# Reworked tail of the last GRU step: last state update split into kept and moved parts summed in PSUM, and the previous slot's output added per quarter during the step

A Trainium2 kernel in raw Bass, reviewed for correctness before it was run.

## The reference

~~~python
import numpy as np
import jax
import jax.numpy as jnp
def _softmax(x, axis=-1):
    return jax.nn.softmax(x, axis=axis)
def _gelu(x):
    return jax.nn.gelu(x, approximate=True)
def _silu(x):
    return jax.nn.silu(x)
def _sigmoid(x):
    return jax.nn.sigmoid(x)
def _layernorm(x, axis=-1, eps=1e-5):
    m = jnp.mean(x, axis=axis, keepdims=True)
    v = jnp.var(x, axis=axis, keepdims=True)
    return (x - m) / jnp.sqrt(v + eps)
def _scatter_add(tgt, idx, src, axis=0):
    return tgt.at[idx].add(src)
def _segment_sum(src, seg, n):
    return jax.ops.segment_sum(src, seg, n)
kernel_name = 'mk_adj_preln_d2_adj_128_8f1b4a'
def setup_inputs(seed: int = 0):
    np.random.seed(seed)
    _w = jnp.asarray
    def _rec_inputs():
        import jax
        import jax.numpy as jnp
        _gk = jax.random.key(seed)
        x = 7.22e-05 + 1 * jax.random.normal(jax.random.fold_in(_gk, 1), (16, 1024, 128), jnp.float32)
        _a = jax.random.bernoulli(jax.random.fold_in(_gk, 2), 0.015625, (1024, 1024))
        _a = jnp.logical_or(_a, jnp.eye(1024, dtype=bool))
        _af = _a.astype(jnp.float32)
        _af = _af * jax.random.uniform(jax.random.fold_in(_gk, 3), (1024, 1024), jnp.float32, 0.05, 1)
        adj = _af
        return x, adj
    x, adj = _rec_inputs()
    def _L0_gnn_setup():
        import jax, jax.numpy as jnp
        import numpy as np
        B, N, C_IN, C_OUT = (8, 8192, 128, 128)
        key = jax.random.key(seed)
        k1, k2, k3, k4 = jax.random.split(key, 4)
        stdv = 1.0 / np.sqrt(C_OUT)
        X = jax.random.normal(k1, (B, N, C_IN), dtype=jnp.float32)
        adj = jax.random.uniform(k2, (N, N), dtype=jnp.float32)
        weight = jax.random.uniform(k3, (C_IN, C_OUT), minval=-stdv, maxval=stdv, dtype=jnp.float32)
        bias = jax.random.uniform(k4, (C_OUT,), minval=-stdv, maxval=stdv, dtype=jnp.float32)
        return {'X': X, 'adj': adj, 'weight': weight, 'bias': bias}
    _L0_gnn_all = _L0_gnn_setup()
    _L0_gnn_in = {k: v for k, v in _L0_gnn_all.items() if k in ('weight', 'bias', )}
    del _L0_gnn_all
    def _L1_gnn_setup():
        import jax, jax.numpy as jnp
        import numpy as np
        B, N, D = (32, 1024, 128)
        TIME_STEP = 5
        key = jax.random.key(seed)
        ks = jax.random.split(key, 12)
        s2 = 1.0 / np.sqrt(2 * D)
        s1 = 1.0 / np.sqrt(D)
        return {'input': jax.random.normal(ks[0], (B, N, D), jnp.float32), 'in_matrix': jax.random.uniform(ks[1], (N, N), jnp.float32), 'out_matrix': jax.random.uniform(ks[2], (N, N), jnp.float32), 'w3_w': jax.random.normal(ks[3], (D, 2 * D), jnp.float32) * s2, 'w3_b': jnp.zeros((D,), jnp.float32), 'u3_w': jax.random.normal(ks[4], (D, D), jnp.float32) * s1, 'u3_b': jnp.zeros((D,), jnp.float32), 'w4_w': jax.random.normal(ks[5], (D, 2 * D), jnp.float32) * s2, 'w4_b': jnp.zeros((D,), jnp.float32), 'w5_w': jax.random.normal(ks[6], (D, 2 * D), jnp.float32) * s2, 'w5_b': jnp.zeros((D,), jnp.float32), 'u5_w': jax.random.normal(ks[7], (D, D), jnp.float32) * s1, 'u5_b': jnp.zeros((D,), jnp.float32), 'time_step': TIME_STEP}
    _L1_gnn_all = _L1_gnn_setup()
    _L1_gnn_in = {k: v for k, v in _L1_gnn_all.items() if k in ('w3_w', 'w3_b', 'u3_w', 'u3_b', 'w4_w', 'w4_b', 'w5_w', 'w5_b', 'u5_w', 'u5_b', )}
    del _L1_gnn_all
    return {
        "x": x,
        "adj": adj,
        "L0_gnn_weight": _L0_gnn_in["weight"],
        "L0_gnn_bias": _L0_gnn_in["bias"],
        "L1_gnn_w3_w": _L1_gnn_in["w3_w"],
        "L1_gnn_w3_b": _L1_gnn_in["w3_b"],
        "L1_gnn_u3_w": _L1_gnn_in["u3_w"],
        "L1_gnn_u3_b": _L1_gnn_in["u3_b"],
        "L1_gnn_w4_w": _L1_gnn_in["w4_w"],
        "L1_gnn_w4_b": _L1_gnn_in["w4_b"],
        "L1_gnn_w5_w": _L1_gnn_in["w5_w"],
        "L1_gnn_w5_b": _L1_gnn_in["w5_b"],
        "L1_gnn_u5_w": _L1_gnn_in["u5_w"],
        "L1_gnn_u5_b": _L1_gnn_in["u5_b"],
    }
def reference(x, adj, L0_gnn_weight, L0_gnn_bias, L1_gnn_w3_w, L1_gnn_w3_b, L1_gnn_u3_w, L1_gnn_u3_b, L1_gnn_w4_w, L1_gnn_w4_b, L1_gnn_w5_w, L1_gnn_w5_b, L1_gnn_u5_w, L1_gnn_u5_b):
    import jax
    import jax.numpy as jnp
    def _L0_gnn_ref(X, adj, weight, bias):
        import jax, jax.numpy as jnp
        import numpy as np
        B, N, C_IN, C_OUT = (8, 8192, 128, 128)
        support = jnp.einsum('bnc,co->bno', X, weight)
        out = jnp.einsum('nm,bmo->bno', adj, support)
        return out + bias
    def _L1_gnn_ref(input, in_matrix, out_matrix, w3_w, w3_b, u3_w, u3_b, w4_w, w4_b, w5_w, w5_b, u5_w, u5_b, time_step):
        import jax, jax.numpy as jnp
        import numpy as np
        B, N, D = (32, 1024, 128)
        TIME_STEP = 5
        def step(h, _):
            m_in = jnp.einsum('nm,bmd->bnd', in_matrix, h)
            m_out = jnp.einsum('nm,bmd->bnd', out_matrix, h)
            av = jnp.concatenate([m_in, m_out], axis=-1)
            u3 = h @ u3_w.T + u3_b
            z = jax.nn.sigmoid(av @ w3_w.T + w3_b + u3)
            r = jax.nn.sigmoid(av @ w4_w.T + w4_b + u3)
            hv = jnp.tanh(av @ w5_w.T + w5_b + (r * h @ u5_w.T + u5_b))
            h = (1.0 - z) * h + z * hv
            return (h, None)
        h, _ = jax.lax.scan(step, input, None, length=time_step)
        return h
    h = jnp.maximum(_layernorm(x, axis=-1), 0.0)
    x = x + _L0_gnn_ref(h, adj, L0_gnn_weight, L0_gnn_bias)
    h = jnp.maximum(_layernorm(x, axis=-1), 0.0)
    x = x + _L1_gnn_ref(h, adj, adj, L1_gnn_w3_w, L1_gnn_w3_b, L1_gnn_u3_w, L1_gnn_u3_b, L1_gnn_w4_w, L1_gnn_w4_b, L1_gnn_w5_w, L1_gnn_w5_b, L1_gnn_u5_w, L1_gnn_u5_b, 5)
    return x
_drawn_inputs = setup_inputs
def setup_inputs(seed=0):
    import zlib
    import numpy as np
    out = dict(_drawn_inputs(seed))
    spreads = {'L1_gnn_w3_b': (0.0, 0.1),
     'L1_gnn_u3_b': (0.0, 0.1),
     'L1_gnn_w4_b': (0.0, 0.8),
     'L1_gnn_w5_b': (0.0, 0.1),
     'L1_gnn_u5_b': (0.0, 0.1)}
    factors = {}
    for name, (base, spread) in spreads.items():
        noise = np.random.default_rng([zlib.crc32(name.encode()), seed]).standard_normal(out[name].shape)
        drawn = base * np.exp(spread * noise) if base else spread * noise
        out[name] = jnp.asarray(drawn.astype(out[name].dtype))
    for name, factor in factors.items():
        out[name] = (out[name] * factor).astype(out[name].dtype)
    return out
~~~

## The kernel before

This version passed the check below.

Parts that the change does not touch are left out, as marked.

~~~python
import concourse.bass as bass
from concourse import mybir
from contextlib import ExitStack
def gnn_kernel(nc, x, adj, w0, b0, w3, b3, u3, c3, w4, b4, w5, b5, u5, c5, out):
    F32 = mybir.dt.float32
    F16 = mybir.dt.float16
    I32 = mybir.dt.int32
    ACT = mybir.ActivationFunctionType
    ALU = mybir.AluOpType
    BATCHES, NODES, D = x.shape
    P = 128
    BLOCKS = NODES // P
    HALF = NODES // 2
    HB = BLOCKS // 2
    GROUPS = BATCHES // 4
    STEPS = 5
    END = STEPS - 1
    ROUNDS = 2 + 2 * STEPS
    EPS = 1e-5
    K_A0, K_S1, K_S2, K_A1, K_S3, K_B1, K_S4 = range(7)
    KS = 7
    STEP_ORDER = (K_A0, K_S1, K_S2, K_A1, K_S3, K_B1, K_S4)
    LAYER_ORDER = (K_A0, K_S1, K_S2, K_S3, K_A1, K_B1, K_S4)
    K_Y12 = KS
    DIRECT = ((0, K_A0, K_A1), (2, K_A0, K_A1), (3, K_Y12, K_S4), (1, K_Y12, K_S4))
    DIRECT_RANK = {0: 0, 2: 1, 3: 2, 1: 3}
    PLACE = {K_A0: 0, K_A1: 1, K_B1: 3, K_S2: 4, K_S4: 5, K_S3: 6, K_S1: 7}
    QUARTERS = (0, 3, 2, 1)
    POS = {0: 0, 3: 1, 2: 2, 1: 3}
    SIDES = (slice(0, 4, 3), slice(1, 3))
    SCALE16 = 1024.0
    TOP_EXP = 12
    M_SCALE = 2.0 ** -21
    M_EXP = 10 - 21
    EXP_UNIT = float(1 << 23)
    LEAST_EXP = 37.0
    NEWTON_STEPS = 3
    MOMENT_OPS = 6 + 4 * NEWTON_STEPS
    RSQRT_GUESS = float(0x5F3759DF)
# ... lines 40 to 43 left out
    with ctx:
        def sb(name, shape, dt=F32):
            return ctx.enter_context(nc.sbuf_tensor(name, shape, dt))
        def two(name, shape, dt=F32):
            return [sb(f"{name}_{s}", shape, dt) for s in range(2)]
        def bank(name):
            return ctx.enter_context(nc.psum_tensor(name, [P, HALF], F32))
        def sem(name):
            return ctx.enter_context(nc.semaphore(name))
        t_hi = sb("t_hi", [P, KS, HB, HALF], F16)
        t_lo = sb("t_lo", [P, KS, HB, HALF], F16)
        area = sb("area", [P, 4, 4, HALF])
        adj_in = area[:, :, :, :].rearrange("p a q n -> p (a q n)").rearrange("p (b m) -> p b m", b=BLOCKS)
        h = [area[:, 0, :, :], area[:, 1, :, :]]
        z = area[:, 2, :, :]
        state_sum = z
        ident = sb("ident", [P, P])
        ones = sb("ones", [P, P])
        block_max = sb("block_max", [P, BLOCKS])
        tops = sb("tops", [P, 2])
        top_diag = sb("top_diag", [P, 2, P])
        top = sb("top", [P, 2])
        top_exp = sb("top_exp", [P, 2], I32)
        top_scale = sb("top_scale", [P, 2])
        top_inv = sb("top_inv", [P, 2])
        m_inv = sb("m_inv", [P, 1])
        l0_inv = sb("l0_inv", [P, 1])
        L0, WZR, WR, WV, UZR, UV = range(6)
        GATES, CAND = range(2)
        w_hi = sb("w_hi", [P, 6, D], F16)
        w_lo = sb("w_lo", [P, 6, D], F16)
        w_max = sb("w_max", [P, 5])
        w_exp = sb("w_exp", [P, 2], I32)
        w_scale = sb("w_scale", [P, 2])
        w_inv = sb("w_inv", [P, 2])
        BZ, BR, BV = range(3)
        bias_in = sb("bias_in", [P, 5])
# ... lines 81 to 94 left out
        END_PLACE = ((0, 1, 2, 3), (0, 4, 2, 7))
        END_PARTS = ((slice(0, 2), slice(2, 4)), (slice(0, 8, 4), slice(2, 8, 5)))
# ... lines 97 to 120 left out
        U_BANK = {0: ps_u[0], 3: ps_u[1], 2: ps_u[2], 1: ps_u[0]}
        V_BANK = {0: ps_v[0], 3: ps_v[1], 2: ps_v[0], 1: ps_v[1]}
        L_BANK = {0: ps_v[0], 3: ps_v[1], 2: ps_u[0], 1: ps_u[1]}
        END_BANK = {0: ps_u[0], 3: ps_u[1], 2: ps_u[2], 1: ps_a}
        ps_adj = ps_u + ps_v
        P_BANK = {K_A0: ps_a, K_S1: ps_c, K_S2: ps_a, K_A1: ps_b, K_S3: ps_a, K_B1: ps_a, K_S4: ps_c}
        OPENS = (K_A0, K_S1, K_A1)
# ... lines 128 to 149 left out
        t_lo_done = sem("t_lo_done")
        x_loaded = [sem(f"x_loaded{k}") for k in range(4)]
        stored = [sem(f"stored{k}") for k in range(4)]
        turn_asked = sem("turn_asked")
        turned_hi = [sem(f"turned_hi{k}") for k in range(KS)]
        turned_lo = [sem(f"turned_lo{k}") for k in range(KS)]
        end_hi_in = [sem(f"end_hi_in{k}") for k in range(2)]
        end_lo_in = [sem(f"end_lo_in{k}") for k in range(2)]
        first_in = [[sem(f"first_in{s}{k}") for k in range(2)] for s in range(2)]
        prod_done = sem("prod_done")
        r_done = sem("r_done")
        z_done = sem("z_done")
        v_done = sem("v_done")
        l0_done = sem("l0_done")
        end_done = sem("end_done")
        evac_done = sem("evac_done")
        m_hi_done = sem("m_hi_done")
        h16_hi_done = sem("h16_hi_done")
        s16_hi_done = sem("s16_hi_done")
        r_ready = sem("r_ready")
        z_ready = sem("z_ready")
        rh_hi_done = sem("rh_hi_done")
        cand_ready = sem("cand_ready")
        y_ready = [sem(f"y_ready{layer}") for layer in range(2)]
        n_hi_done = [sem(f"n_hi_done{layer}") for layer in range(2)]
        c_done = sem("c_done")
        m_lo_done = sem("m_lo_done")
        h16_lo_done = sem("h16_lo_done")
        s_done = sem("s_done")
        s16_lo_done = sem("s16_lo_done")
        rh_done = sem("rh_done")
# ... lines 181 to 193 left out
        moment_op = [sem(f"moment_op{layer}") for layer in range(2)]
        def quarter(t, q):
            return t[:, HB * q:HB * (q + 1), :]
        def flat(t):
# ... lines 198 to 202 left out
        T_ROWS = {K_A0: A11, K_A1: A12, K_Y12: A21, K_S4: A22, K_S1: A11, K_S2: t2_rows, K_S3: A21, K_B1: A12}
        T_ORDER = (K_A0, K_A1, K_Y12, K_S4, K_S1, K_S2, K_S3, K_B1)
        def t_block(half, k):
            return y12[half] if k == K_Y12 else (t_hi, t_lo)[half][:, k, :, :]
        T_RANK = {k: n for n, k in enumerate(T_ORDER)}
        T_SUMMED = {K_S1: 1, K_S2: 2, K_S3: 3, K_B1: 4}
        def all_rounds(layer, step):
            layer(0, 0)
            layer(0, 1)
            for p in range(GROUPS):
# ... lines 213 to 220 left out
                step(p, END, 1)
        def final(p):
            return p == GROUPS - 1
        def layer_before(p, t, slot):
# ... lines 225 to 231 left out
        def n_sum(p, t, slot):
            return 2 * END * p + 2 * t + slot
        def n_layer(p, slot):
            return 2 * p + slot
        def in_ny(p, slot):
# ... lines 237 to 253 left out
        def moments(e, p, layer, slot):
# ... lines 255 to 262 left out
            e.tensor_tensor(g[:, :], st[:, :, 1], st[:, :, 4], op=ALU.subtract)
            e.tensor_tensor(v[:, :], st[:, :, 2], st[:, :, 5], op=ALU.add).then_inc(op, 1)
            e.wait_ge(op, c + 1)
            e.tensor_tensor(g[:, :], g[:, :], g[:, :], op=ALU.mult)
# ... lines 267 to 306 left out
        def _(sp):
            def batches(p, slot):
                return slice(4 * p + 2 * slot, 4 * p + 2 * slot + 2)
            def load_x(p, slot):
                n = n_layer(p, slot)
                if n == 3:
                    sp.wait_ge(t_lo_done, (KS + 1) * HB)
                if n >= 4:
                    sp.wait_ge(stored[n % 4], 16 * (n // 4))
                sp.dma_start(xr[n % 4].rearrange("p (n b) d -> p n (b d)", n=2),
                             x_dram[:, batches(p, slot), :]).then_inc(x_loaded[n % 4], 16)
            def store(p, slot):
                n = n_layer(p, slot)
                sp.wait_ge(out_ready, 2 * n + 2)
                sp.dma_start(out_dram[:, batches(p, slot), :],
                             xr[n % 4].rearrange("p (n b) d -> p n (b d)", n=2)
                             ).then_inc(stored[n % 4], 16)
            def turn(p, t, slot, g):
                s, e = n_step(p, t, slot), n_sum(p, t, slot)
                if t == 0 and slot == 0:
                    for k in range(2):
                        sp.wait_ge(first_in[1][k], 4 * 16 * (p + 1))
                for k, hi_done, hi, lo_done, lo in (
                        (K_A0, (h16_hi_done, 2 * s + 1), h16_hi[slot][:, 0, :],
# ... lines 331 to 338 left out
                        (K_S4, (s16_hi_done, 2 * e + 2), s16_hi[:, 3, :], (s16_lo_done, 2 * e + 2), s16_lo[:, 3, :])):
                    sp.wait_ge(prod_done, made(g, k))
                    sp.wait_ge(*hi_done)
                    sp.dma_start_transpose(nx_hi[:, PLACE[k], :, :], hi).then_inc(turned_hi[k], 16)
                    sp.wait_ge(*lo_done)
                    sp.dma_start_transpose(nx_lo[:, PLACE[k], :, :], lo).then_inc(turned_lo[k], 16)
            def turn_end(p, slot):
                s = n_step(p, END, slot)
                if slot == 0:
                    for k in (K_S1, K_S2, K_S3, K_S4):
                        sp.wait_ge(turned_hi[k], 16 * 2 * END * (p + 1))
                        sp.wait_ge(turned_lo[k], 16 * 2 * END * (p + 1))
                else:
                    for k in range(2):
                        sp.wait_ge(first_in[0][k], 4 * 16 * (p + 2))
                for q in QUARTERS:
                    done, place = 2 * s + 1 + POS[q] // 2, END_PLACE[slot][q]
                    if slot == 1 and q != 2:
                        sp.wait_ge(prod_done, made(g_step(p + 1, 0, 0), {0: K_A0, 3: K_S1, 1: K_S2}[q]))
                    sp.wait_ge(h16_hi_done, done)
                    sp.dma_start_transpose(n16_hi[slot][:, place, :, :], h16_hi[slot][:, q, :]
                                           ).then_inc(end_hi_in[q // 2], 16)
                    sp.wait_ge(h16_lo_done, done)
                    sp.dma_start_transpose(n16_lo[slot][:, place, :, :], h16_lo[slot][:, q, :]
                                           ).then_inc(end_lo_in[q // 2], 16)
            def turn_first(p, slot):
                n = n_layer(p, slot)
                if p > 0:
                    for k in range(2):
                        sp.wait_ge(end_hi_in[k], 2 * 16 * (n - 1))
                        sp.wait_ge(end_lo_in[k], 2 * 16 * (n - 1))
                for q in range(4):
                    for done, source, dest in ((n_hi_done[1], ny_hi if in_ny(p, slot) else nx_hi, h16_hi[slot]),
                                               (n_lo_done[1], ny_lo if in_ny(p, slot) else nx_lo, h16_lo[slot])):
                        sp.wait_ge(done, 4 * n + 1 + q // 2)
                        sp.dma_start_transpose(dest[:, q, :].rearrange("p (b n) -> p b n", b=HB),
                                               flat(source[:, q, :, :])).then_inc(first_in[slot][q // 2], 16)
            load_x(0, 0)
            for b in range(BLOCKS):
                sp.dma_start(adj_in[:, b, :], adj_dram[b, :, :]).then_inc(adj_in_done[b], 16)
            load_x(0, 1)
            def layer(p, slot):
# ... lines 381 to 394 left out
                    store(p - 1, 1)
                if steps_ahead(p, t, slot, 2, 1):
                    load_x(p + 1, 1)
                if t == END and slot == 1:
                    if final(p):
                        turn_end(p, 0)
                    else:
                        turn_first(p + 1, 0)
                elif t == END:
                    turn(p, t - 1, 1, g)
                elif slot == 1:
                    turn(p, t, 0, g)
                elif t > 0:
                    turn(p, t - 1, 1, g)
            all_rounds(layer, step)
            store(GROUPS - 1, 0)
            n = n_layer(GROUPS - 1, 1)
            for q in QUARTERS:
                sp.wait_ge(out_ready, 2 * n + 1 + POS[q])
                sp.dma_start(out_dram[:, BATCHES - 2 + q // 2, (q % 2) * HB * D:(q % 2 + 1) * HB * D],
                             flat(quarter(xr[n % 4], q))).then_inc(stored[n % 4], 16)
            for k in range(4):
                sp.wait_ge(stored[k], 16 * (GROUPS // 2 + (3 if n % 4 == k else 0)))
        @block.gpsimd
        def _(pool):
            pool.memset(ones[:, :], 1.0)
            pool.memset(ident[:, :], 0.0).then_inc(ident_done, 1)
            pool.wait_ge(ident_done, 1)
            pool.affine_select(out=ident[:, :], in_=ident[:, :], compare_op=ALU.not_equal, fill=1.0, base=0,
                               pattern=[[-1, P]], channel_multiplier=1).then_inc(ident_done, 1)
            def scale_weights():
                pool.wait_ge(top_ready, 1)
                pool.wait_ge(w_maxed, 1)
                nc.gpsimd.tensor_scalar(w_max[:, 3:5], w_max[:, 3:5], 1.0 / SCALE16, None, ALU.mult)
                nc.gpsimd.tensor_scalar(w_max[:, 0:3], w_max[:, 0:3], m_inv[:, :], 1.0, ALU.mult, ALU.mult
                                        ).then_inc(w_op, 1)
                pool.wait_ge(w_op, 1)
                nc.gpsimd.tensor_scalar(w_max[:, 1:2], w_max[:, 1:2], w_max[:, 0:1], None, ALU.max)
                nc.gpsimd.tensor_scalar(w_max[:, 2:3], w_max[:, 2:3], w_max[:, 4:5], None, ALU.max
                                        ).then_inc(w_op, 1)
                pool.wait_ge(w_op, 2)
                nc.gpsimd.tensor_scalar(w_max[:, 1:2], w_max[:, 1:2], w_max[:, 3:4], None, ALU.max).then_inc(w_op, 1)
                pool.wait_ge(w_op, 3)
                nc.gpsimd.tensor_scalar(w_exp[:, :], w_max[:, 1:3].bitcast(I32), 1.0 / EXP_UNIT, LEAST_EXP,
                                        ALU.mult, ALU.max).then_inc(w_op, 1)
                pool.wait_ge(w_op, 4)
                nc.gpsimd.tensor_scalar(w_scale[:, :].bitcast(I32), w_exp[:, :], -EXP_UNIT,
                                        (254 + TOP_EXP) * EXP_UNIT, ALU.mult, ALU.add)
                nc.gpsimd.tensor_scalar(w_inv[:, :].bitcast(I32), w_exp[:, :], EXP_UNIT, -TOP_EXP * EXP_UNIT,
                                        ALU.mult, ALU.add).then_inc(w_op, 1)
                pool.wait_ge(w_op, 5)
                for w, by, also in ((WZR, GATES, m_inv[:, :]), (WR, GATES, m_inv[:, :]), (WV, CAND, m_inv[:, :]),
                                    (UZR, GATES, 1.0 / SCALE16), (UV, CAND, 1.0 / SCALE16)):
                    last = nc.gpsimd.tensor_scalar(w_raw[:, w, :], w_raw[:, w, :], w_scale[:, by:by + 1], also,
                                                   ALU.mult, ALU.mult)
                last.then_inc(w_scaled, 1)
            def bias_x(p, slot):
                n = n_layer(p, slot)
                pool.wait_ge(b0_in, 16)
                pool.wait_ge(y_ready[0], 4 * n + 4)
                pool.dma_start(xr[n % 4], b0_rows[:, :].unsqueeze(1).to_broadcast([P, 2 * BLOCKS, D]),
                               accum_op=ALU.add).then_inc(x_biased[slot], 16)
            for slot in range(2):
                moments(pool, 0, 0, slot)
            scale_weights()
            for slot in range(2):
                bias_x(0, slot)
            for p in range(1, GROUPS):
                for slot in range(2):
                    moments(pool, p, 0, slot)
                for slot in range(2):
                    bias_x(p, slot)
                for slot in range(2):
                    moments(pool, p, 1, slot)
        @block.tensor
        def _(pe):
            pe.wait_ge(ident_done, 2)
            def transpose_rows(k, js=range(HB)):
                for j in js:
                    unit = HB * T_RANK[k] + j
                    if k in T_SUMMED:
                        pe.wait_ge(t_sum_done, T_SUMMED[k])
                    else:
# ... lines 478 to 481 left out
                    for i in range(HB):
                        last = nc.tensor.transpose(ps_adj[unit % len(ps_adj)][:, i * P:(i + 1) * P],
                                                   T_ROWS[k][:, j, :, i], ident[:, :])
                    last.then_inc(adjT_done, 1)
            def transpose_weights():
                pe.wait_ge(w_scaled, 1)
                pe.wait_ge(t_lo_done, HB * (T_RANK[K_S1] + 1))
                pe.wait_ge(m_lo_done, 3)
                for k in range(1, 6):
                    last = nc.tensor.transpose((ps_v[1], ps_c)[k // 5][:, (k - 1) % 4 * D:((k - 1) % 4 + 1) * D],
                                               w_raw[:, k, :], ident[:, :])
                last.then_inc(wT_done, 1)
            def block_product(k, a_hi, a_lo, js=range(HB)):
                opens, o = k in OPENS, P_BANK[k]
# ... lines 496 to 500 left out
                if js[-1] == HB - 1:
                    last.then_inc(prod_done, 1)
            def bank_free(g, k):
                if k == K_A0 and g == 2:
                    pe.wait_ge(m_lo_done, 4 * g)
                elif k == K_A0 and g > 0:
                    pe.wait_ge(m_lo_done, 4 * (g - 1) + 1 + POS[2])
                elif k == K_S1 and g > 0:
                    pe.wait_ge(c_done, 3 * g)
# ... lines 510 to 517 left out
            def direct_product(g, q):
# ... lines 519 to 524 left out
                for half, k in enumerate(DIRECT[DIRECT_RANK[q]][1:]):
                    pe.wait_ge(t_hi_done, HB * (T_RANK[k] + 1))
                    pe.wait_ge(t_lo_done, HB * (T_RANK[k] + 1))
                    pe.wait_ge(n_hi_done[0], 4 * g + 2 * batch + 2)
                    pe.wait_ge(n_lo_done[0], 4 * g + 2 * batch + 2)
                    for j in range(HB):
                        for n, (a, b) in enumerate(((ny_hi, 0), (ny_hi, 1), (ny_lo, 0))):
                            last = nc.tensor.matmul(o[:, :], a[:, 4 * g + q - q % 2 + half, j, :],
                                                    t_block(b, k)[:, j, :], start=(half == 0 and j == 0 and n == 0),
                                                    stop=(half == 1 and j == HB - 1 and n == 2))
                last.then_inc(prod_done, KS - 3 if DIRECT_RANK[q] == 3 else 1)
            def split_count(n, k):
                return 4 * n + {K_A0: 1, K_A1: 1, K_B1: 2, K_S1: 3, K_S2: 3, K_S3: 4, K_S4: 4}[k]
# ... lines 538 to 592 left out
            def layer_out(p, slot, q):
                g, n = g_layer(p, slot), n_layer(p, slot)
                pe.wait_ge(m_hi_done, 4 * g + (DIRECT_RANK if p == 0 else POS)[q] + 1)
                pe.wait_ge(m_lo_done, 4 * g + (DIRECT_RANK if p == 0 else POS)[q] + 1)
                for k in range(HB):
                    c = slice(k * P, (k + 1) * P)
# ... lines 599 to 601 left out
                    last = nc.tensor.matmul(out_block, m_lo[:, q, c], w_hi[:, L0, :], start=False, stop=True)
                last.then_inc(l0_done, 1)
            def layer(p, slot):
                if p == 0 and slot == 0:
# ... lines 606 to 608 left out
                    nc.tensor.matmul(ps_c[:, 0:2 * P], ones[:, :], top_diag[:, :, :].rearrange("p k n -> p (k n)"),
                                     start=True, stop=True).then_inc(top_spread, 1)
                    transpose_rows(K_A1, range(1, HB))
                    direct_product(0, 0)
# ... lines 613 to 645 left out
            def step(p, t, slot):
# ... lines 647 to 651 left out
                else:
                    if s > 0:
                        pe.wait_ge(cand_ready, 4 * s)
                        pe.wait_ge(z_ready, 4 * s)
                    for q in QUARTERS[3:] if p == 0 and t == 0 else QUARTERS:
                        layer_out(*before, q)
# ... lines 658 to 666 left out
                if before is not None:
                    pe.wait_ge(x1_ready, 4 * n_layer(*before) + 4)
                if s > 0:
                    pe.wait_ge(z_ready, 4 * s)
                u_product(slot, 0)
                u_product(slot, 3)
# ... lines 673 to 677 left out
                z_product(s, 0)
                r_product(g, 2)
                z_product(s, 3)
                pe.wait_ge(z_ready, 4 * s + 1)
                u_product(slot, 1)
                r_product(g, 1)
                v_product(s, 0)
                z_product(s, 2)
                v_product(s, 3)
                z_product(s, 1)
            all_rounds(layer, step)
            s = n_step(GROUPS - 1, END, 1)
            v_product(s, 2)
            v_product(s, 1)
            pe.wait_ge(z_ready, 4 * s + 4)
            for q in QUARTERS:
                pe.wait_ge(h_ready, 2 * s + 1 + POS[q] // 2)
                for k in range(HB):
                    last = nc.tensor.transpose(END_BANK[q][:, k * P:(k + 1) * P], h[1][:, q, k * P:(k + 1) * P],
                                               ident[:, :])
                last.then_inc(end_done, 1)
        @block.scalar
        def _(act):
            act.dma_start(w_raw[:, L0, :], w0).then_inc(w0_in, 16)
            nc.scalar.preload_act_table(ACT.Sigmoid)
            act.wait_ge(adj_in_done[HB - 1], 16)
            for n, w in enumerate((w3, w4, w5)):
                act.dma_start(w_in[:, 2 * n:2 * n + 2, :], w.rearrange("o (a c) -> o a c", a=2)
                              ).then_inc(weights_in, 16)
            for k, w in ((UZR, u3), (UV, u5)):
                act.dma_start(w_raw[:, k, :], w).then_inc(weights_in, 16)
            for n, v in enumerate((b3, c3, b4, b5, c5)):
                act.dma_start(bias_in[:, n:n + 1], v.rearrange("(d a) -> d a", a=1)).then_inc(biases_in, 16)
            act.dma_start(b0_rows[:, :], b0.partition_broadcast(P)).then_inc(b0_in, 16)
            def round_rows(k, js=range(HB)):
                for j in js:
                    unit = HB * T_RANK[k] + j
# ... lines 715 to 726 left out
            def ysc_free(p, layer, slot):
                if layer == 0 and slot == 0 and p > 0:
                    act.wait_ge(n_lo_done[1], 4 * n_layer(p - 1, 1) + 4)
                elif layer == 0 and slot == 1:
                    act.wait_ge(n_lo_done[0], 4 * n_layer(p, 0) + 4)
                elif layer == 1 and slot == 0:
                    act.wait_ge(n_lo_done[0], 4 * n_layer(p, 1) + 4)
                elif layer == 1 and slot == 1:
                    act.wait_ge(n_lo_done[1], 4 * n_layer(p, 0) + 4)
            def normalise(p, layer, slot, quarters=range(4)):
                n = n_layer(p, slot)
# ... lines 738 to 741 left out
                for q in quarters:
                    for b in range(HB * q, HB * (q + 1)):
                        last = nc.scalar.activation(ysc[:, b, :], source[:, b, :], ACT.Relu,
                                                    bias=shift[slot][:, b:b + 1], scale=rstd[slot][:, b:b + 1])
                    last.then_inc(y_ready[layer], 1)
            def round_n(p, layer, slot, part):
                n, dest = n_layer(p, slot), nx_hi if layer == 1 and not in_ny(p, slot) else ny_hi
# ... lines 749 to 761 left out
            def round_h(s, slot, side):
                act.wait_ge(h_ready, 2 * s + side + 1)
                nc.scalar.activation(h16_hi[slot][:, SIDES[side], :], h[slot][:, SIDES[side], :], ACT.Copy
                                     ).then_inc(h16_hi_done, 1)
            def round_s(p, t, slot, part):
# ... lines 767 to 771 left out
                if p > 0 and t == 0 and slot == 0:
                    act.wait_ge(out_ready, 4 * p - 2)
                nc.scalar.activation(s16_hi[:, 2 * part:2 * part + 2, :], state_sum[:, 2 * part:2 * part + 2, :],
                                     ACT.Copy).then_inc(s16_hi_done, 1)
            def evacuate(g, s, n, order=STEP_ORDER):
                k, q = ((K_A0, 0), (K_S2, 1), (K_S3, 3))[n]
                act.wait_ge(prod_done, made(g, k, order))
                if s > 0:
                    act.wait_ge(h_ready, 2 * (s - 1) + 1 + POS[q] // 2)
                if g > 2:
                    act.wait_ge(m_lo_done, 4 * (g - 1) + POS[q] + 1)
                nc.scalar.activation(m_sum[:, q, :], ps_a[:, :], ACT.Copy).then_inc(evac_done, 1)
            def round_m(g, q, order=STEP_ORDER):
                if g < 2:
                    if g == 1:
                        act.wait_ge(l0_done, POS[q] + 1)
                    act.wait_ge(prod_done, made_direct(g, q))
                    source = direct_bank(g, q)[:, :]
# ... lines 790 to 970 left out
        def _(dve):
# ... lines 972 to 1114 left out
            def rest_m(g, q):
                dve.wait_ge(m_hi_done, 4 * g + (DIRECT_RANK if g < 2 else POS)[q] + 1)
                source = ps_a[:, :] if q == 2 else m_sum[:, q, :]
                if g < 2:
                    source = direct_bank(g, q)[:, :]
                nc.vector.scalar_tensor_tensor(out=m_lo[:, q, :], in0=source, scalar=M_SCALE, in1=m_hi[:, q, :],
                                               op0=ALU.mult, op1=ALU.subtract).then_inc(m_lo_done, 1)
            def new_state(s, slot, side):
                part = (slice(None), SIDES[side], slice(None))
                dve.wait_ge(cand_ready, 4 * s + 2 * side + 2)
                nc.vector.scalar_tensor_tensor(out=cand[part], in0=cand[part], scalar=SCALE16, in1=h[slot][part],
                                               op0=ALU.mult, op1=ALU.subtract).then_inc(diff_done, 1)
                dve.wait_ge(z_ready, 4 * s + 2 * side + 2)
                dve.wait_ge(diff_done, 2 * s + side + 1)
                nc.vector.tensor_mul(cand[part], cand[part], z[part]).then_inc(zdiff_done, 1)
                dve.wait_ge(zdiff_done, 2 * s + side + 1)
                nc.vector.tensor_add(h[slot][part], h[slot][part], cand[part]).then_inc(h_ready, 1)
            def rest_h16(s, slot, side):
                part = (slice(None), SIDES[side], slice(None))
                dve.wait_ge(h16_hi_done, 2 * s + side + 1)
                nc.vector.tensor_sub(h16_lo[slot][part], h[slot][part], h16_hi[slot][part]).then_inc(h16_lo_done, 1)
            def sum_state(e, s, slot, k):
                a0, a1, b0_, b1 = (h[slot][:, q, :] for q in range(4))
                s1, s2, s3, s4 = (state_sum[:, q, :] for q in range(4))
                if k == 0:
                    dve.wait_ge(h_ready, 2 * s + 2)
                    nc.vector.tensor_add(s1, b0_, b1).then_inc(s_done, 1)
                elif k == 1:
# ... lines 1143 to 1156 left out
            def times_h(s, slot, q):
                dve.wait_ge(r_ready, 4 * s + POS[q] + 1)
                nc.vector.tensor_mul(rh[:, q, :], rh[:, q, :], h[slot][:, q, :]).then_inc(rh_done, 1)
            def rest_rh(s, q):
                dve.wait_ge(rh_hi_done, 4 * s + POS[q] + 1)
                nc.vector.tensor_sub(rh_lo[:, q, :], rh[:, q, :], rh_hi[:, q, :]).then_inc(rh_lo_done, 1)
            def output(p, slot, high, batch):
                n = n_layer(p, slot)
                x1 = xr[n % 4][:, BLOCKS * batch:BLOCKS * (batch + 1), :].rearrange("p (q b) d -> p q (b d)", q=2)
                part = (n16_hi if high else n16_lo)[slot][:, END_PARTS[slot][batch], :, :].rearrange("p q b d -> p q (b d)")
                dve.wait_ge((end_hi_in if high else end_lo_in)[batch], 2 * 16 * (n + 1))
                if high:
                    dve.wait_ge(out_lo_ready, 2 * n + batch + 1)
                nc.vector.scalar_tensor_tensor(out=x1, in0=part, scalar=1.0 / SCALE16, in1=x1, op0=ALU.mult,
                                               op1=ALU.add).then_inc(out_ready if high else out_lo_ready, 1)
            def layer(p, slot):
                g = g_layer(p, slot)
                if p == 0 and slot == 0:
                    statistics0(0, 0)
                    for b in range(BLOCKS):
                        block_top(b)
                    top_factors()
                    rest_rows(K_A0)
                    rest_n(0, 0, 0, 0)
                    rest_rows(K_A1)
                    rest_n(0, 0, 0, 1)
                    statistics0(0, 1)
                    rest_rows(K_Y12)
                    sum_weights()
                    sum_biases()
                    sum_rows(K_S1)
# ... lines 1188 to 1241 left out
            def step(p, t, slot):
# ... lines 1243 to 1268 left out
                        for high in (False, True):
                            for batch in range(2):
                                output(p, 0, high, batch)
                        rest_n(p + 1, 1, 0, 1)
                    layer_sum(*before)
                    if t == 0:
                        moments(dve, 0, 1, 1)
                    if t == END and slot == 0:
                        rest_n(p + 1, 0, 1, 0)
                        rest_n(p + 1, 0, 1, 1)
                if first0 and p > 0:
                    rest_n(p, 1, 1, 0)
                elif first0:
                    first_h(0, 0)
                sum_m(g, 0)
                if steps_ahead(p, t, slot, END, 1):
                    sum_n(p + 1, 1, 0, [0])
                if sums:
                    rest_s(e, 0)
                rest_m(g, 0)
                sum_m(g, 3)
                if sums:
                    rest_s(e, 1)
                rest_m(g, 3)
                if steps_ahead(p, t, slot, END, 0):
                    sum_n(p + 1, 0, 1, [0])
                if steps_ahead(p, t, slot, END, 1):
                    sum_n(p + 1, 1, 0, [1])
                if first0 and p == 0:
                    rest_n(0, 1, 1, 0)
                if first0:
                    rest_n(p, 1, 1, 1)
                rest_m(g, 2)
                if t == 0:
                    dve.wait_ge(h_first_done, 2 * n_layer(p, slot) + 2)
                times_h(s, slot, 0)
                times_h(s, slot, 3)
                if first0:
                    sum_n(p, 1, 1, [0])
                rest_rh(s, 0)
                sum_m(g, 1)
                rest_rh(s, 3)
                rest_m(g, 1)
                if steps_ahead(p, t, slot, END, 0):
                    sum_n(p + 1, 0, 1, [1])
                if steps_ahead(p, t, slot, 3, 0):
                    rest_n(p + 1, 0, 0, 0)
                if steps_ahead(p, t, slot, 3, 1):
                    sum_n(p + 1, 0, 0, [1])
                times_h(s, slot, 2)
                if first0:
                    sum_n(p, 1, 1, [1])
                if steps_ahead(p, t, slot, END, 1):
                    rest_n(p + 1, 1, 0, 2)
                times_h(s, slot, 1)
                rest_rh(s, 2)
                rest_rh(s, 1)
                if first0:
                    rest_n(p, 1, 1, 2)
                    first_h(p, 1)
                if steps_ahead(p, t, slot, END, 1):
                    rest_n(p + 1, 1, 0, 3)
                    first_h(p + 1, 0)
                if steps_ahead(p, t, slot, 1, 1):
                    statistics0(p + 1, 0)
                if steps_ahead(p, t, slot, 2, 1):
                    statistics0(p + 1, 1)
                if steps_ahead(p, t, slot, 3, 0):
                    rest_n(p + 1, 0, 0, 1)
                    sum_n(p + 1, 0, 0, [0])
                if steps_ahead(p, t, slot, 3, 1):
                    rest_n(p + 1, 0, 0, 2)
                    rest_n(p + 1, 0, 0, 3)
                if t == END and slot == 1 and final(p):
                    for high in (False, True):
                        for batch in range(2):
                            output(p, 0, high, batch)
                if p > 0 and t in (1, 2) and slot == 0:
                    for batch in range(2):
                        output(p - 1, 1, t == 2, batch)
            dve.sem_inc(c_done, 6)
            dve.sem_inc(n_sum_done[0], 8)
            all_rounds(layer, step)
            s, n = n_step(GROUPS - 1, END, 1), n_layer(GROUPS - 1, 1)
            new_state(s, 1, 0)
            new_state(s, 1, 1)
            for q in QUARTERS:
                dve.wait_ge(end_done, POS[q] + 1)
                x1 = flat(quarter(xr[n % 4], q))
                nc.vector.scalar_tensor_tensor(out=x1, in0=END_BANK[q][:, :], scalar=1.0 / SCALE16, in1=x1,
                                               op0=ALU.mult, op1=ALU.add).then_inc(out_ready, 1)
_INS = ["x", "adj", "L0_gnn_weight", "L0_gnn_bias", "L1_gnn_w3_w", "L1_gnn_w3_b", "L1_gnn_u3_w", "L1_gnn_u3_b",
        "L1_gnn_w4_w", "L1_gnn_w4_b", "L1_gnn_w5_w", "L1_gnn_w5_b", "L1_gnn_u5_w", "L1_gnn_u5_b"]
def kernel(**inputs):
    import numpy as _np
    import concourse.bacc as _bacc
    from concourse import mybir as _mybir
    from concourse.bass_utils import run_bass_kernel_spmd as _run
    nc = _bacc.Bacc("TRN2", target_bir_lowering=False, num_devices=1)
    arrays, args = {}, []
    for name in _INS:
        a = _np.ascontiguousarray(inputs[name])
        arrays[f"in_{name}_dram"] = a
        args.append(nc.dram_tensor(f"in_{name}_dram", a.shape, _mybir.dt.from_np(a.dtype), kind="ExternalInput").ap())
    shape = inputs["x"].shape
    args.append(nc.dram_tensor("out_0_dram", shape, _mybir.dt.float32, kind="ExternalOutput").ap())
# ... lines 1375 to 1378 left out
~~~

## The change

The change shortens the end of the kernel, where the last group's second slot runs with nothing left to overlap. The final state is built from two terms, `(z - 1) * h` as soon as z is known and `1024 * cand * z` as soon as the candidate is known. Two quarters join the terms on the Vector engine, and the other two are joined in PSUM by matmuls against a negated identity and the identity. The output of the last group's first slot is moved from the end of the step into its gaps, one quarter at a time, and stored one batch at a time.

~~~diff
--- before.py
+++ after.py
@@ -61,8 +61,9 @@
         ones = sb("ones", [P, P])
         block_max = sb("block_max", [P, BLOCKS])
         tops = sb("tops", [P, 2])
         top_diag = sb("top_diag", [P, 2, P])
+        minus_ident = top_diag[:, 0, :]
         top = sb("top", [P, 2])
         top_exp = sb("top_exp", [P, 2], I32)
         top_scale = sb("top_scale", [P, 2])
         top_inv = sb("top_inv", [P, 2])
@@ -161,8 +162,13 @@
         z_done = sem("z_done")
         v_done = sem("v_done")
         l0_done = sem("l0_done")
         end_done = sem("end_done")
+        minus_done = sem("minus_done")
+        last_part_done = sem("last_part_done")
+        kept_done = sem("kept_done")
+        moved_done = sem("moved_done")
+        last_h_done = sem("last_h_done")
         evac_done = sem("evac_done")
         m_hi_done = sem("m_hi_done")
         h16_hi_done = sem("h16_hi_done")
         s16_hi_done = sem("s16_hi_done")
@@ -406,16 +412,21 @@
                     turn(p, t, 0, g)
                 elif t > 0:
                     turn(p, t - 1, 1, g)
             all_rounds(layer, step)
-            store(GROUPS - 1, 0)
+            n = n_layer(GROUPS - 1, 0)
+            for k, batch in enumerate((1, 0)):
+                sp.wait_ge(out_ready, 2 * n + 1 + k)
+                sp.dma_start(out_dram[:, BATCHES - 4 + batch, :], xr[n % 4][:, BLOCKS * batch:BLOCKS * (batch + 1), :
+                                                                            ].rearrange("p b d -> p (b d)")
+                             ).then_inc(stored[n % 4], 16)
             n = n_layer(GROUPS - 1, 1)
             for q in QUARTERS:
                 sp.wait_ge(out_ready, 2 * n + 1 + POS[q])
                 sp.dma_start(out_dram[:, BATCHES - 2 + q // 2, (q % 2) * HB * D:(q % 2 + 1) * HB * D],
                              flat(quarter(xr[n % 4], q))).then_inc(stored[n % 4], 16)
             for k in range(4):
-                sp.wait_ge(stored[k], 16 * (GROUPS // 2 + (3 if n % 4 == k else 0)))
+                sp.wait_ge(stored[k], 16 * (GROUPS // 2 + {n % 4: 3, (n - 1) % 4: 1}.get(k, 0)))
         @block.gpsimd
         def _(pool):
             pool.memset(ones[:, :], 1.0)
             pool.memset(ident[:, :], 0.0).then_inc(ident_done, 1)
@@ -458,8 +469,10 @@
                 moments(pool, 0, 0, slot)
             scale_weights()
             for slot in range(2):
                 bias_x(0, slot)
+            pool.wait_ge(top_spread, 1)
+            nc.gpsimd.tensor_scalar(minus_ident, ident[:, :], -1.0, None, ALU.mult).then_inc(minus_done, 1)
             for p in range(1, GROUPS):
                 for slot in range(2):
                     moments(pool, p, 0, slot)
                 for slot in range(2):
@@ -689,14 +702,34 @@
             s = n_step(GROUPS - 1, END, 1)
             v_product(s, 2)
             v_product(s, 1)
             pe.wait_ge(z_ready, 4 * s + 4)
-            for q in QUARTERS:
-                pe.wait_ge(h_ready, 2 * s + 1 + POS[q] // 2)
+            pe.wait_ge(minus_done, 1)
+            def turn_kept(q):
+                pe.wait_ge(kept_done, POS[q] + 1)
                 for k in range(HB):
-                    last = nc.tensor.transpose(END_BANK[q][:, k * P:(k + 1) * P], h[1][:, q, k * P:(k + 1) * P],
-                                               ident[:, :])
+                    c = slice(k * P, (k + 1) * P)
+                    nc.tensor.matmul(END_BANK[q][:, c], h[1][:, q, c], minus_ident, start=(k == 0), stop=False,
+                                     skip_group_check=(k > 0))
+            def turn_moved(q):
+                pe.wait_ge(moved_done, POS[q] + 1)
+                for k in range(HB):
+                    c = slice(k * P, (k + 1) * P)
+                    last = nc.tensor.matmul(END_BANK[q][:, c], cand[:, q, c], ident[:, :], start=False,
+                                            stop=(k == HB - 1), skip_group_check=True)
                 last.then_inc(end_done, 1)
+            def turn_state(q):
+                pe.wait_ge(last_h_done, POS[q] + 1)
+                for k in range(HB):
+                    c = slice(k * P, (k + 1) * P)
+                    last = nc.tensor.transpose(END_BANK[q][:, c], cand[:, q, c], ident[:, :])
+                last.then_inc(end_done, 1)
+            turn_state(0)
+            turn_kept(2)
+            turn_state(3)
+            turn_kept(1)
+            turn_moved(2)
+            turn_moved(1)
         @block.scalar
         def _(act):
             act.dma_start(w_raw[:, L0, :], w0).then_inc(w0_in, 16)
             nc.scalar.preload_act_table(ACT.Sigmoid)
@@ -1168,8 +1201,33 @@
                 if high:
                     dve.wait_ge(out_lo_ready, 2 * n + batch + 1)
                 nc.vector.scalar_tensor_tensor(out=x1, in0=part, scalar=1.0 / SCALE16, in1=x1, op0=ALU.mult,
                                                op1=ALU.add).then_inc(out_ready if high else out_lo_ready, 1)
+            def last_output(q, high, second):
+                n = n_layer(GROUPS - 1, 0)
+                x1 = quarter(xr[n % 4], q)
+                dve.wait_ge((end_hi_in if high else end_lo_in)[q // 2], 2 * 16 * n + (16 if q % 3 == 0 else 32))
+                if second:
+                    dve.wait_ge(last_part_done, POS[q] + 1)
+                op = nc.vector.scalar_tensor_tensor(
+                    out=x1, in0=(n16_hi if high else n16_lo)[0][:, END_PLACE[0][q], :, :], scalar=1.0 / SCALE16,
+                    in1=x1, op0=ALU.mult, op1=ALU.add)
+                if not second:
+                    op.then_inc(last_part_done, 1)
+                elif q in (1, 2):
+                    op.then_inc(out_ready, 1)
+            def keep(s, q):
+                dve.wait_ge(z_ready, 4 * s + POS[q] + 1)
+                nc.vector.scalar_tensor_tensor(out=h[1][:, q, :], in0=z[:, q, :], scalar=1.0, in1=h[1][:, q, :],
+                                               op0=ALU.subtract, op1=ALU.mult).then_inc(kept_done, 1)
+            def move(s, q):
+                dve.wait_ge(cand_ready, 4 * s + POS[q] + 1)
+                nc.vector.scalar_tensor_tensor(out=cand[:, q, :], in0=cand[:, q, :], scalar=SCALE16, in1=z[:, q, :],
+                                               op0=ALU.mult, op1=ALU.mult).then_inc(moved_done, 1)
+            def last_h(q):
+                dve.wait_ge(kept_done, POS[q] + 1)
+                dve.wait_ge(moved_done, POS[q] + 1)
+                nc.vector.tensor_sub(cand[:, q, :], cand[:, q, :], h[1][:, q, :]).then_inc(last_h_done, 1)
             def layer(p, slot):
                 g = g_layer(p, slot)
                 if p == 0 and slot == 0:
                     statistics0(0, 0)
@@ -1280,17 +1338,27 @@
                     rest_n(p, 1, 1, 0)
                 elif first0:
                     first_h(0, 0)
                 sum_m(g, 0)
+                last = t == END and slot == 1 and final(p)
+                if last:
+                    last_output(0, True, False)
+                    last_output(0, False, True)
+                    last_output(3, True, False)
+                    last_output(3, False, True)
                 if steps_ahead(p, t, slot, END, 1):
                     sum_n(p + 1, 1, 0, [0])
                 if sums:
                     rest_s(e, 0)
                 rest_m(g, 0)
                 sum_m(g, 3)
+                if last:
+                    last_output(2, True, False)
                 if sums:
                     rest_s(e, 1)
                 rest_m(g, 3)
+                if last:
+                    last_output(2, False, True)
                 if steps_ahead(p, t, slot, END, 0):
                     sum_n(p + 1, 0, 1, [0])
                 if steps_ahead(p, t, slot, END, 1):
                     sum_n(p + 1, 1, 0, [1])
@@ -1308,22 +1376,31 @@
                 rest_rh(s, 0)
                 sum_m(g, 1)
                 rest_rh(s, 3)
                 rest_m(g, 1)
+                if last:
+                    last_output(1, True, False)
                 if steps_ahead(p, t, slot, END, 0):
                     sum_n(p + 1, 0, 1, [1])
                 if steps_ahead(p, t, slot, 3, 0):
                     rest_n(p + 1, 0, 0, 0)
                 if steps_ahead(p, t, slot, 3, 1):
                     sum_n(p + 1, 0, 0, [1])
                 times_h(s, slot, 2)
+                if last:
+                    last_output(1, False, True)
+                    keep(s, 0)
                 if first0:
                     sum_n(p, 1, 1, [1])
                 if steps_ahead(p, t, slot, END, 1):
                     rest_n(p + 1, 1, 0, 2)
                 times_h(s, slot, 1)
                 rest_rh(s, 2)
+                if last:
+                    keep(s, 3)
                 rest_rh(s, 1)
+                if last:
+                    keep(s, 2)
                 if first0:
                     rest_n(p, 1, 1, 2)
                     first_h(p, 1)
                 if steps_ahead(p, t, slot, END, 1):
@@ -1338,21 +1415,22 @@
                     sum_n(p + 1, 0, 0, [0])
                 if steps_ahead(p, t, slot, 3, 1):
                     rest_n(p + 1, 0, 0, 2)
                     rest_n(p + 1, 0, 0, 3)
-                if t == END and slot == 1 and final(p):
-                    for high in (False, True):
-                        for batch in range(2):
-                            output(p, 0, high, batch)
                 if p > 0 and t in (1, 2) and slot == 0:
                     for batch in range(2):
                         output(p - 1, 1, t == 2, batch)
             dve.sem_inc(c_done, 6)
             dve.sem_inc(n_sum_done[0], 8)
             all_rounds(layer, step)
             s, n = n_step(GROUPS - 1, END, 1), n_layer(GROUPS - 1, 1)
-            new_state(s, 1, 0)
-            new_state(s, 1, 1)
+            move(s, 0)
+            last_h(0)
+            keep(s, 1)
+            move(s, 3)
+            last_h(3)
+            move(s, 2)
+            move(s, 1)
             for q in QUARTERS:
                 dve.wait_ge(end_done, POS[q] + 1)
                 x1 = flat(quarter(xr[n % 4], q))
                 nc.vector.scalar_tensor_tensor(out=x1, in0=END_BANK[q][:, :], scalar=1.0 / SCALE16, in1=x1,
~~~

## The check

The check is the build for the chip, then a run in the instruction-level simulator with its race detector on. The run must end, and the outputs must be finite and agree with the reference within bounds. The ways it can end:

A. it passes
B. a data race: two accesses to the same memory (SBUF, PSUM or DRAM) that nothing orders, a PSUM bank conflict among them
C. a semaphore race: a wait that different increments can meet, or an increment or clear that is not ordered with a wait and can change what the wait sees
D. deadlock or hang: instructions wait on each other for ever, whether the build finds the cycle, the simulator stops, or the run times out
E. NaN or inf turns up in an output or on the way
F. wrong values: finite, but they differ from the reference by more than the check allows
G. a read of memory that was never written or still holds another tile's data, or an access out of bounds
H. the build refuses the kernel: no space, an operand or instruction that the hardware rules do not allow, or a check of the builder such as low-precision accumulation
I. the chip stops the program with an error

## The review, before the run

Numbers: GROUPS = 4, END = 4. The slot output that moved has n = 6, and the last slot has n = 7.

**Transposed end state, SP to DVE (least trusted).** `turn_end(3, 0)` issues transposes in the order q = 0, 3, 2, 1. Each increments `end_hi_in[q // 2]` or `end_lo_in[q // 2]` by 16, so q = 0 and q = 1 share one semaphore and q = 3 and q = 2 share the other.
- Six earlier calls leave each semaphore at 192.
- The old `output` waited for `2 * 16 * (n + 1)` = 224, which needs both DMAs of the pair.
- The new wait is `2 * 16 * n + (16 if q % 3 == 0 else 32)`, so q = 0 and q = 3 wait for only 208.
- SP issues q = 1 after `h16_hi_done` and `h16_lo_done` reach 2s+2. It waits neither for q = 0's transfer nor for the DVE's 208 wait, so both DMAs can be in flight.
- Either +16, or a mixture of partial increments, can then meet 208. The DVE could read `n16_hi[0][:, 0]` before its transpose has landed.

The Trainium skill's DMA page says that one queue does not order completions, and that two in-flight DMAs sharing a semaphore make such a wait unsafe. Everywhere else shown, waits take the full count or use separate semaphores: `adj_in_done[b]`, `turned_hi[k]`, `first_in[s][k]`. Only a FIFO model of the SP queue would excuse this wait.

**Counts for the moved output.** `last_part_done` goes 1 to 4 in the order 0, 3, 2, 1, matching `POS[q] + 1`. `out_ready` stands at 12 before n = 6. The second op of q = 2 makes it 13 and that of q = 1 makes it 14. SP stores batch 1 at 13 and batch 0 at 14. The q = 3 and q = 0 ops without an `out_ready` increment precede these on the same in-order engine. Slot n = 7 then waits for 15 to 18, as before.

**Stores.** `stored[2]` ends at 16·3 and `stored[3]` at 16·5, both matching the dictionary. Batches 12 and 13 are `BATCHES - 4 + batch`. Safe.

**`minus_ident` over `top_diag[:, 0, :]`.** Pool waits for `top_spread`, which the PE matmul that reads `top_diag` increments. PE waited for `ident_done` 2 first, so Pool's read of `ident` is ordered too. PE waits for `minus_done` before use. Safe.

**`h[1]` overwritten by `keep`.** `times_h` for the same quarter precedes it, and `rest_rh` for that quarter has waited on ACT's `rh_hi_done`. `kept_done` runs 1 to 4 in QUARTERS order. PE reads quarters 2 and 1 at 3 and 4. Safe.

**`cand`.** `move` waits for `cand_ready` 4s+POS+1. `last_h` waits for both `kept_done` and `moved_done`. PE then waits for `last_h_done` or `moved_done`. Safe.

**Deadlock.** `keep(s, 0)` needs z of quarter 0, which PE computes before the r product of quarter 1. `keep(s, 3)` and `keep(s, 2)` follow `rest_rh(s, 2)` and `rest_rh(s, 1)` respectively, and their z products do not need quarter 1's rh. No visible cycle. No visible wait remains on the missing last `h_ready`.

**PSUM.** PE waits for `z_ready` 4s+4 before reusing `ps_u`, and the visible waits cover `ps_a`. In `turn_kept`, only k = 0 uses `start=True`. It clears the bank's bits, later columns overwrite, and `turn_moved` accumulates. `end_done` follows order 0, 3, 2, 1. An objection to the partly skipped group check is a small risk.

**Numerics.** `1024·cand·z − (z−1)·h` equals the old update. The sign through `minus_ident` is right.

Chances: A 0.28, B 0.06, C 0.56, D 0.03, E 0.01, F 0.02, G 0.01, H 0.03, I 0.00.

Forecast: C

## The result

The version failed with a semaphore race.

~~~text
SemaphoreRace: DVE (I-18381) waits for semaphore $152 end_hi_in1 >= 208, which can be met by SP (I-1513) (incremented it to 208) and also by SP (I-1517) (incremented it to 224): on hardware the wait may pass after either.
~~~

## The repair

A later version passed the same check. Against the failing version:

~~~diff
--- before.py
+++ after.py
@@ -158,18 +158,20 @@
         end_lo_in = [sem(f"end_lo_in{k}") for k in range(2)]
         first_in = [[sem(f"first_in{s}{k}") for k in range(2)] for s in range(2)]
         prod_done = sem("prod_done")
         r_done = sem("r_done")
         z_done = sem("z_done")
         v_done = sem("v_done")
         l0_done = sem("l0_done")
         end_done = sem("end_done")
         minus_done = sem("minus_done")
+        last_hi_in = [sem(f"last_hi_in{q}") for q in range(4)]
+        last_lo_in = [sem(f"last_lo_in{q}") for q in range(4)]
         last_part_done = sem("last_part_done")
         kept_done = sem("kept_done")
         moved_done = sem("moved_done")
         last_h_done = sem("last_h_done")
         evac_done = sem("evac_done")
         m_hi_done = sem("m_hi_done")
         h16_hi_done = sem("h16_hi_done")
         s16_hi_done = sem("s16_hi_done")
         r_ready = sem("r_ready")
@@ -357,22 +359,22 @@
                 else:
                     for k in range(2):
                         sp.wait_ge(first_in[0][k], 4 * 16 * (p + 2))
                 for q in QUARTERS:
                     done, place = 2 * s + 1 + POS[q] // 2, END_PLACE[slot][q]
                     if slot == 1 and q != 2:
                         sp.wait_ge(prod_done, made(g_step(p + 1, 0, 0), {0: K_A0, 3: K_S1, 1: K_S2}[q]))
                     sp.wait_ge(h16_hi_done, done)
                     sp.dma_start_transpose(n16_hi[slot][:, place, :, :], h16_hi[slot][:, q, :]
-                                           ).then_inc(end_hi_in[q // 2], 16)
+                                           ).then_inc(last_hi_in[q] if final(p) else end_hi_in[q // 2], 16)
                     sp.wait_ge(h16_lo_done, done)
                     sp.dma_start_transpose(n16_lo[slot][:, place, :, :], h16_lo[slot][:, q, :]
-                                           ).then_inc(end_lo_in[q // 2], 16)
+                                           ).then_inc(last_lo_in[q] if final(p) else end_lo_in[q // 2], 16)
             def turn_first(p, slot):
                 n = n_layer(p, slot)
                 if p > 0:
                     for k in range(2):
                         sp.wait_ge(end_hi_in[k], 2 * 16 * (n - 1))
                         sp.wait_ge(end_lo_in[k], 2 * 16 * (n - 1))
                 for q in range(4):
                     for done, source, dest in ((n_hi_done[1], ny_hi if in_ny(p, slot) else nx_hi, h16_hi[slot]),
                                                (n_lo_done[1], ny_lo if in_ny(p, slot) else nx_lo, h16_lo[slot])):
@@ -702,26 +704,26 @@
             s = n_step(GROUPS - 1, END, 1)
             v_product(s, 2)
             v_product(s, 1)
             pe.wait_ge(z_ready, 4 * s + 4)
             pe.wait_ge(minus_done, 1)
             def turn_kept(q):
                 pe.wait_ge(kept_done, POS[q] + 1)
                 for k in range(HB):
                     c = slice(k * P, (k + 1) * P)
-                    nc.tensor.matmul(END_BANK[q][:, c], h[1][:, q, c], minus_ident, start=(k == 0), stop=False,
+                    nc.tensor.matmul(END_BANK[q][:, c], h[1][:, q, c], minus_ident, start=(k == 0), stop=True,
                                      skip_group_check=(k > 0))
             def turn_moved(q):
                 pe.wait_ge(moved_done, POS[q] + 1)
                 for k in range(HB):
                     c = slice(k * P, (k + 1) * P)
                     last = nc.tensor.matmul(END_BANK[q][:, c], cand[:, q, c], ident[:, :], start=False,
-                                            stop=(k == HB - 1), skip_group_check=True)
+                                            stop=True, skip_group_check=True)
                 last.then_inc(end_done, 1)
             def turn_state(q):
                 pe.wait_ge(last_h_done, POS[q] + 1)
                 for k in range(HB):
                     c = slice(k * P, (k + 1) * P)
                     last = nc.tensor.transpose(END_BANK[q][:, c], cand[:, q, c], ident[:, :])
                 last.then_inc(end_done, 1)
             turn_state(0)
             turn_kept(2)
@@ -1199,19 +1201,19 @@
                 part = (n16_hi if high else n16_lo)[slot][:, END_PARTS[slot][batch], :, :].rearrange("p q b d -> p q (b d)")
                 dve.wait_ge((end_hi_in if high else end_lo_in)[batch], 2 * 16 * (n + 1))
                 if high:
                     dve.wait_ge(out_lo_ready, 2 * n + batch + 1)
                 nc.vector.scalar_tensor_tensor(out=x1, in0=part, scalar=1.0 / SCALE16, in1=x1, op0=ALU.mult,
                                                op1=ALU.add).then_inc(out_ready if high else out_lo_ready, 1)
             def last_output(q, high, second):
                 n = n_layer(GROUPS - 1, 0)
                 x1 = quarter(xr[n % 4], q)
-                dve.wait_ge((end_hi_in if high else end_lo_in)[q // 2], 2 * 16 * n + (16 if q % 3 == 0 else 32))
+                dve.wait_ge((last_hi_in if high else last_lo_in)[q], 16)
                 if second:
                     dve.wait_ge(last_part_done, POS[q] + 1)
                 op = nc.vector.scalar_tensor_tensor(
                     out=x1, in0=(n16_hi if high else n16_lo)[0][:, END_PLACE[0][q], :, :], scalar=1.0 / SCALE16,
                     in1=x1, op0=ALU.mult, op1=ALU.add)
                 if not second:
                     op.then_inc(last_part_done, 1)
                 elif q in (1, 2):
                     op.then_inc(out_ready, 1)
~~~

## Which parts matter

Each of these was run through the same check:

- only the part of the repair at lines 167 to 167 (from `last_part_done = sem("last_part_done")`) of the failing version: failed with a semaphore race, as before
- only the part of the repair at lines 711 to 711 (from `nc.tensor.matmul(END_BANK[q][:, c], h[1][:, q, c], minus_ident, start=`) of the failing version: failed with a semaphore race, as before
- only the part of the repair at lines 718 to 718 (from `stop=(k == HB - 1), skip_group_check=True)`) of the failing version: failed with a semaphore race, as before
- the repair without its part at lines 366 to 369 (from `).then_inc(end_hi_in[q // 2], 16)`) of the failing version: deadlocked ("DeadlockException: Deadlock detected! / simulate(): machine quiescent with 19 timeline(s) still parked — deadlock: /   core 0 I-11392: parked on DeviceAcquire { device: Engine { engine: PE, component: WAIT_STAGE }, role: OTHER, parts: DeviceParts { mask: 65535, mode: 0 } }")
- the repair without its part at lines 718 to 718 (from `stop=(k == HB - 1), skip_group_check=True)`) of the failing version: passed the check
- the repair without its part at lines 1208 to 1208 (from `dve.wait_ge((end_hi_in if high else end_lo_in)[q // 2], 2 * 16 * n + (`) of the failing version: deadlocked ("DeadlockException: Deadlock detected! / simulate(): machine quiescent with 19 timeline(s) still parked — deadlock: /   core 0 I-11392: parked on DeviceAcquire { device: Engine { engine: PE, component: WAIT_STAGE }, role: OTHER, parts: DeviceParts { mask: 65535, mode: 0 } }")

## Why

**The lines.** `turn_end` issues its transposes in the order `QUARTERS` = 0, 3, 2, 1. Each adds 16 to `end_hi_in[q // 2]` or `end_lo_in[q // 2]`. Quarters 0 and 1 therefore share one semaphore of each kind, and quarters 3 and 2 share the other. The new `last_output` waits for `2 * 16 * n + (16 if q % 3 == 0 else 32)`. For q = 0 and q = 3 that wait falls between two increments of a shared semaphore.

**The arithmetic.** The slot is n = 6. The six earlier `turn_end` calls each add 32 to each semaphore, so each stands at 192. In the seventh call, `end_hi_in[1]` goes to 208 with quarter 3 and to 224 with quarter 2. These are the two SP increments in the message. Every other visible wait on these semaphores is a multiple of 32, so the DVE wait for 208 on `end_hi_in1` is the one in `last_output(3, True, False)`.

**Why nothing orders them.** Between the hi transposes of quarter 3 and quarter 2, SP waits only on `h16_lo_done` and `h16_hi_done`. It waits neither for quarter 3's transposes to finish nor for the DVE to pass its wait. Both transposes can be in flight, and either +16 can lift 192 to 208. If quarter 2 finishes first, the DVE can read `n16_hi[0]` at place 3 before quarter 3 has landed there. The old `output` waited for 224, which needs both transposes.

The 208 waits on `end_hi_in[0]`, `end_lo_in[0]` and `end_lo_in[1]` have the same form. The tool reported only `end_hi_in1`. SP issues quarter 2 before quarter 1, so that pair is the first to have both hi transposes issued, which fits. The tool's reporting order is not shown.

**What cures it.** Three parts of the repair work together:
- the new semaphores `last_hi_in[q]` and `last_lo_in[q]`;
- the increments in `turn_end`, sent to them when `final(p)`;
- the wait `dve.wait_ge((last_hi_in if high else last_lo_in)[q], 16)`.

In the visible code the final group calls `turn_end` only for slot 0. Each new semaphore therefore receives one DMA's 16, and 16 can mean only that this quarter has landed. This removes the early read itself and does not merely silence the check.

**What the partial runs show.**
- Adding the semaphores alone left the race.
- Without the new increments the run deadlocked. SP's `turn_end` still raised `end_hi_in` and `end_lo_in`, and DVE's `last_output` in the same final step waited on `last_hi_in`, which no line raised.
- Without the new wait it deadlocked too. SP raised `last_hi_in` and `last_lo_in`, `end_hi_in` stayed at 192, and DVE's `last_output` waited for 208.

The printed deadlock line names a parked PE instruction. Which wait that is, the text does not say.

**What has nothing to do with it.** Each of the two `stop` changes, tried alone, left the race. The repair without the one in `turn_moved` passed, so that one is not needed. The repair without `stop=True` in `turn_kept` was not run. Whether `stop=False` there would bring another complaint once the race is gone is open. The three curing parts without either `stop` change were not run.

## On a chip

Yes, it could do harm: the Trainium skill's DMA page ("DMA: Bandwidth & Descriptors") says that DMAs issued from one engine need not complete in order, and that two in flight on one semaphore can together meet a wait before the earlier one has landed. The DVE would then add whatever `n16_hi[0]` or `n16_lo[0]` held before, and the output would be wrong with no error raised. How often this would happen for these transposes is not shown.

## The review in hindsight

The forecast was right, in letter and in cause. The deciding step was to set the new count of 208 beside the old one: "The old `output` waited for `2 * 16 * (n + 1)` = 224, which needs both DMAs of the pair." The next step was to ask what SP waits for before it issues the second DMA of a pair, and to find that it waits for neither the first transfer nor the DVE. The review also compared the wait with other DMA semaphores in the printed code, which it found to be separate or waited on at full count.

It worked the example through for quarters 0 and 1, while the tool named `end_hi_in1`, the semaphore of quarters 3 and 2. The review had stated that pair's sharing and its 208 wait, so this is a difference of example only. In the 3 and 2 pair the second hi transpose follows the first with a single lo transpose between them, so it was the plainer case to write out.

The review gave the group check a small risk. The failing version reached a simulator race report, so the build did not refuse it. The repair without the `stop` change in `turn_moved` passed. The `stop=False` in `turn_kept` remains untested apart from the race.

## What to carry to other kernels

When a wait for a whole batch of DMAs is split into waits for its parts, look at which DMAs share each semaphore. While two such DMAs can be in flight together, a wait at a value between their increments does not say which one has landed, so check what the issuing engine waits for before it issues the second. Give each in-flight DMA that is waited on separately its own semaphore, and move the increments and the waits together: in the runs above, either one moved without the other deadlocked.
